# A change to a kernel

A Trainium2 kernel in Tile for eight cores. Each change is traced through the code before it is run; then its result is given, and at the end why.

## The inputs

From the reference program:

~~~python
kernel_name = 'mk_adaln_d1_jaxref_r8_71baa8'
_drawn_inputs = setup_float32
def setup_float32(seed: int=0):
    np.random.seed(seed)
    _w = jnp.asarray
    def _L0_attn_setup():
        import jax, jax.numpy as jnp
        import numpy as np
        HIDDEN = 256
        KEY = 256
        EPS = 1e-05
        key = jax.random.key(0)
        k1, k2, k3 = jax.random.split(key, 3)
        B, S = (4, 256)
        x = jax.random.normal(k1, (B, S, HIDDEN), dtype=jnp.float32)
        bq = 1.0 / np.sqrt(HIDDEN)
        qkv = jax.random.uniform(k2, (HIDDEN, KEY * 3), minval=-bq, maxval=bq, dtype=jnp.float32)
        bo = 1.0 / np.sqrt(KEY)
        o_proj = jax.random.uniform(k3, (KEY, HIDDEN), minval=-bo, maxval=bo, dtype=jnp.float32)
        gamma = jnp.ones((HIDDEN,), dtype=jnp.float32)
        beta = jnp.zeros((HIDDEN,), dtype=jnp.float32)
        return {'x': x, 'qkv': qkv, 'o_proj': o_proj, 'gamma': gamma, 'beta': beta}
    _L0_attn_in = _L0_attn_setup()
    def _L0_ffn_setup():
        import jax, jax.numpy as jnp
        import numpy as np
        TOP_K = 4
        key = jax.random.key(0)
        ks = jax.random.split(key, 8)
        B, S, D, E, H, HS = (2, 256, 256, 16, 128, 512)
        scaled = lambda k, shape, fan: jax.random.normal(k, shape, jnp.float32) * fan ** (-0.5)
        return {'x': jax.random.normal(ks[0], (B, S, D), jnp.float32), 'w_router': scaled(ks[1], (D, E), D), 'we1': scaled(ks[2], (E, D, H), D), 'we3': scaled(ks[3], (E, D, H), D), 'we2': scaled(ks[4], (E, H, D), H), 'ws1': scaled(ks[5], (D, HS), D), 'ws3': scaled(ks[6], (D, HS), D), 'ws2': scaled(ks[7], (HS, D), HS)}
    _L0_ffn_in = _L0_ffn_setup()
    _L0_c = _w((lambda *s: np.random.randn(*s).astype(np.float32) * 0.05)(2, 256))
    _L0_wmod = _w((lambda *s: np.random.randn(*s).astype(np.float32) * 0.05)(256, 6 * 256) * 256 ** (-0.5))
    _d = {'L0_attn_x': _L0_attn_in['x'], 'L0_attn_qkv': _L0_attn_in['qkv'], 'L0_attn_o_proj': _L0_attn_in['o_proj'], 'L0_attn_gamma': _L0_attn_in['gamma'], 'L0_attn_beta': _L0_attn_in['beta'], 'L0_ffn_w_router': _L0_ffn_in['w_router'], 'L0_ffn_we1': _L0_ffn_in['we1'], 'L0_ffn_we3': _L0_ffn_in['we3'], 'L0_ffn_we2': _L0_ffn_in['we2'], 'L0_ffn_ws1': _L0_ffn_in['ws1'], 'L0_ffn_ws3': _L0_ffn_in['ws3'], 'L0_ffn_ws2': _L0_ffn_in['ws2'], 'L0_c': _L0_c, 'L0_wmod': _L0_wmod}
    _x0 = _d['L0_attn_x']
    _d['L0_attn_x'] = jax.random.normal(jax.random.fold_in(jax.random.key(0), 1), (2, 1024, 256), dtype=_x0.dtype)
    del _x0
    return _d
def setup_float32(seed=0):
    import zlib
    import numpy as np
    out = dict(_drawn_inputs(seed))
    spreads = {'L0_attn_gamma': (1.0, 0.6), 'L0_attn_beta': (0.0, 0.8)}
    factors = {'L0_attn_qkv': 5.127,
     'L0_attn_o_proj': 5.288,
     'L0_ffn_w_router': 3.585,
     'L0_ffn_we1': 3.366,
     'L0_ffn_we3': 3.273,
     'L0_ffn_we2': 3.227,
     'L0_ffn_ws1': 7.321,
     'L0_ffn_ws3': 6.899,
     'L0_ffn_ws2': 6.845}
    for name, (base, spread) in spreads.items():
        noise = np.random.default_rng([zlib.crc32(name.encode()), seed]).standard_normal(out[name].shape)
        drawn = base * np.exp(spread * noise) if base else spread * noise
        out[name] = jnp.asarray(drawn.astype(out[name].dtype))
    for name, factor in factors.items():
        out[name] = (out[name] * factor).astype(out[name].dtype)
    return out
def setup_inputs():
    return {k: jnp.asarray(v).astype(jnp.bfloat16) for k, v in setup_float32(0).items()}
~~~

## The kernel

This version passes the check below. Lines that stand in the diff are not repeated here, as marked.

~~~python
# ... lines 1 to 14 stand in the diff
def input_shard_spec():
    return {"L0_attn_x": ("core_a", None, None), "L0_c": ("core_a", None)}
def mask_table():
    t = np.zeros((4, 128, 512), np.float32)
    p = np.arange(128)
    for j in range(4):
        for m in range(4):
            ok = (j ^ m) <= j
            bad = (p[None, :] > p[:, None]) | ((p[None, :] == p[:, None]) & (not ok))
            t[j, :, 128 * m : 128 * m + 128] = np.where(bad, NEG, 0.0)
    return t.astype(ml_dtypes.bfloat16)
# ... lines 26 to 33 stand in the diff
def kernel(tc, ins, outs):
    nc = tc.nc
    out = outs[0]
    x = ins["L0_attn_x"]
# ... lines 38 to 53 stand in the diff
        tc.psum_pool(name="ps", bufs=1) as pp,
    ):
        s.preload_act_table_set("natural_log_exp_and_others")
        T = lambda shape, dt, name: sb.tile(shape, dt, name=name)
        PB = lambda name: pp.tile([128, 512], F32, name=name, tag="b", bufs=6)
        PH = lambda name, dt=F16: pp.tile([128, 1024], dt, name=name, tag="b", bufs=6)
        cT = T([128, 2], BF, "cT")
        s.dma_start(out=cT[:], in_=ins["L0_c"][0].rearrange("(k c) -> k c", c=2))
# ... lines 62 to 68 stand in the diff
        wmod = T([128, 2, 1536], BF, "wmod")
        wmv = ins["L0_wmod"].rearrange("(k c) n -> k c n", c=2)
        s.dma_start(out=wmod[:, :, 0:512], in_=wmv[:, :, 0:512])
        ident = T([128, 128], BF, "ident")
        s.dma_start(out=ident[:], in_=ident_d[:, :])
        qkv = T([128, 2, 768], BF, "qkv")
        sy.dma_start(out=qkv[:], in_=ins["L0_attn_qkv"].rearrange("(c k) n -> k c n", c=2))
        gb_ = T([128, 2, 2], BF, "gb_")
        sy.dma_start(out=gb_[:, 0], in_=ins["L0_attn_gamma"].rearrange("(c k) -> k c", c=2))
        sy.dma_start(out=gb_[:, 1], in_=ins["L0_attn_beta"].rearrange("(c k) -> k c", c=2))
        wo = T([128, 2, 256], BF, "wo")
        sy.dma_start(out=wo[:], in_=ins["L0_attn_o_proj"].rearrange("(c k) n -> k c n", c=2))
        sy.dma_start(out=wmod[:, :, 512:1536], in_=wmv[:, :, 512:1536])
        wr = T([128, 2, 16], BF, "wr")
        ws1 = T([128, 2, 512], BF, "ws1")
        ws3 = T([128, 2, 512], BF, "ws3")
        ws2 = T([128, 4, 256], BF, "ws2")
        w1 = T([128, 16, 2, 128], BF, "w1")
# ... lines 87 to 182 stand in the diff
            for w in range(3):
                tp = PH("wtp", BF)
                tv = tp[:, 0:512].rearrange("p (b d) -> p b d", b=2)
                for b in range(2):
                    for c in range(2):
                        t.transpose(
                            tv[:, b, 128 * c : 128 * c + 128],
                            qkv[:, c, 256 * w + 128 * b : 256 * w + 128 * b + 128], ident[:],
                        )
                s.activation(wT[:, w], tv, AF.Copy)
            mm = T([128, 2, 256], F16, "mm")
            mp = PB("mp")
            mpv = mp[:].rearrange("p (c e) -> p c e", c=2)
            for c in range(2):
                for b in range(2):
                    t.matmul(mpv[:, c], lhsT=wT[:, 0, b, 128 * c : 128 * c + 128], rhs=wT[:, 1, b], start=b == 0, stop=b == 1)
            for c in range(2):
                s.activation(mm[:, c], mpv[:, c], AF.Copy, scale=gbf[:, 0, c : c + 1])
            bps = PB("bps")
            for i, off in enumerate((0, 512)):
                for b in range(2):
                    for c in range(2):
                        t.matmul(
                            bps[:, 2 * i + b : 2 * i + b + 1],
                            lhsT=qkv[:, c, off + 128 * b : off + 128 * b + 128], rhs=gb_[:, 1, c : c + 1],
# ... lines 208 to 214 stand in the diff
                    t.matmul(
# ... lines 216 to 241 stand in the diff
                    t.matmul(psg[:, 256 * i : 256 * i + 256], lhsT=scB[:, c], rhs=wmod[:, c, off : off + 256], start=c == 0, stop=c == 1)
            gg = T([128, 2, 256], F32, "gg")
            gs = T([128, 512], F32, "gs")
            gab = T([128, 512], F32, "gab")
            s.activation(gab[:], psg[:], AF.Abs, scale=2.0)
# ... lines 247 to 296 stand in the diff
                for c in range(2):
                    t.matmul(
                        sp[:].rearrange("p (m i) -> p m i", m=4), lhsT=qT[:, c, 128 * qt : 128 * qt + 128],
                        rhs=zT[:, :, kh, c], start=c == 0, stop=c == 1 and not masked,
# ... lines 301 to 317 stand in the diff
                    i = 0
                    for idx, kh in parts:
                        for m in range(4):
# ... lines 321 to 360 stand in the diff
            m8 = T([128, 2, 8], F32, "m8")
            nm = T([128, 2], F32, "nm")
            lr = T([128, 2, 20], F32, "lr")
            ex = T([128, 2, 2, 16], F32, "ex")
# ... lines 365 to 371 stand in the diff
                    t.matmul(rp[:, 0:16], lhsT=h2[:, k, c], rhs=wr[:, c], start=c == 0, stop=c == 1)
                v.tensor_copy(lg[:, k, 0:16], rp[:, 0:16])
                v.max(m8[:, k], lg[:, k, 0:16])
# ... lines 375 to 428 stand in the diff
                        dst = phys_of(arm, 0)
# ... lines 430 to 443 stand in the diff
~~~

## The check

Each version is built for the chip and then run in the instruction-level simulator with its race detector on. The run must end, and the outputs must be finite and agree with the reference within bounds. A version can fail by a data race, a semaphore race, a deadlock, NaN or inf, wrong values, a read of memory that it has not written, or a refusal by the build. The simulator fills memory that was never written with NaN and refuses most reads of bytes that still belong to an earlier tile. Tile gives a tile its slot at its first write; tiles of one tag take their slots in the order in which the code first writes them, while other ready work may be reordered; a deadlock over slots is found when the kernel is built. The race detector takes semaphore waits and drains, with what follows from them, as order. Queue order serves between TensorE's matmuls and transposes, except in the row-tile case below; on another engine it does not order a compute instruction's write after an earlier compute instruction's read, whatever the distance. It also counts as data races, when nothing orders them, two engines on one PSUM bank and 32-partition quadrant, reads included; two matmuls from different row tiles of one tiling mode into one bank and quadrant; and two Pool instructions in which different Q7 cores both read or both write the same 16 partitions, the cores being counted from each operand's start partition. A wait on an engine's compute instruction covers its earlier compute instructions. Most reads of SBUF or PSUM bytes last written under another tensor's name are refused, padding included.

## Change 1, to the kernel above

~~~diff
--- before.py
+++ after.py
@@ -1,14 +1,15 @@
 import ml_dtypes
 import numpy as np
+import concourse.bass as bass
 from concourse import mybir
 from concourse.libnrt import PhysicalAddress, get_dma_mask_from_physical, logical_to_physical_core_id
 BF = mybir.dt.bfloat16
 F16 = mybir.dt.float16
 F32 = mybir.dt.float32
-I32 = mybir.dt.int32
 AF = mybir.ActivationFunctionType
 ALU = mybir.AluOpType
 AX = mybir.AxisListType
+ENG = mybir.EngineType
 NEG = -1e30
 EPS = 1e-5
 NARM = 512
@@ -26,8 +27,10 @@
 def phys_of(arm, rank):
     lg = arm.logical - arm.logical % 8 + rank
     return logical_to_physical_core_id(lg, arm.node_id_4, trn_type="TRN2")
-def engines(src, dst, n):
-    free = get_dma_mask_from_physical(src, dst)
+def engines(src, dsts, n):
+    free = 0xFFFF
+    for d in dsts:
+        free &= get_dma_mask_from_physical(src, d)
     mine = [e for e in range(16) if free >> e & 1][:n]
     assert len(mine) == n
     return sum(1 << e for e in mine)
@@ -38,16 +41,13 @@
     v, s, t, g, sy = nc.vector, nc.scalar, nc.tensor, nc.gpsimd, nc.sync
     ident_d = nc.inline_tensor(np.eye(128).astype(ml_dtypes.bfloat16), name="ident_tab")
     mask_d = nc.inline_tensor(mask_table(), name="mask_tab")
-    def after(inst, dep, why):
-        tc.add_manual_dep(
-            inst.ins, dep.ins.name,
-            mybir.DependencyInfo(mybir.DependencyClass.Sync, mybir.DependencyReason.DATA), reason=why,
-        )
-    def behind(inst, dep, why):
-        tc.add_manual_dep(
-            inst.ins, dep.ins.name,
-            mybir.DependencyInfo(mybir.DependencyClass.NoSync, mybir.DependencyReason.DATA), reason=why,
-        )
+    cw_d = [nc.dram_tensor(f"cw_dram{k}", [16, 128], BF) for k in range(2)]
+    def dep(inst, on, cls, why):
+        tc.add_manual_dep(inst.ins, on.ins.name, mybir.DependencyInfo(cls, mybir.DependencyReason.DATA), reason=why)
+    def after(inst, on, why):
+        dep(inst, on, mybir.DependencyClass.Sync, why)
+    def behind(inst, on, why):
+        dep(inst, on, mybir.DependencyClass.NoSync, why)
     with (
         tc.sbuf_pool(name="sb", bufs=1) as sb,
         tc.sbuf_pool(name="wk", bufs=3) as wk,
@@ -62,7 +62,7 @@
         xq = T([128, 2, 256], BF, "xq")
         xv = x[0].rearrange("(k p j) d -> j p k d", p=128, j=4)
         masks = T([128, 512], BF, "masks")
-        for arm in tc.SwitchCoreId([mybir.EngineType.SP], n=128):
+        for arm in tc.SwitchCoreId([ENG.SP], n=128):
             j = arm.logical % 4
             sy.dma_start(out=xq[:], in_=xv[j])
             sy.dma_start(out=masks[:], in_=mask_d[j])
@@ -87,96 +87,74 @@
         w3 = T([128, 16, 2, 128], BF, "w3")
         w2 = T([128, 16, 256], BF, "w2")
         sy.dma_start(out=wr[:], in_=ins["L0_ffn_w_router"].rearrange("(k c) n -> k c n", c=2))
-        sy.dma_start(out=ws1[:], in_=ins["L0_ffn_ws1"].rearrange("(k c) n -> k c n", c=2))
-        sy.dma_start(out=ws3[:], in_=ins["L0_ffn_ws3"].rearrange("(k c) n -> k c n", c=2))
-        sy.dma_start(out=ws2[:], in_=ins["L0_ffn_ws2"].rearrange("(n p) d -> p n d", p=128))
         fin = T([128, 8, 2, 256], BF, "fin")
         g.memset(fin[:], 0.0)
         zT = T([128, 4, 2, 2, 128], F16, "zT")
         zn = T([128, 4, 2, 256], F16, "zn")
         eps = T([128, 1], F32, "eps")
+        one = T([128, 1], F32, "one")
+        lg = T([128, 2, 20], F32, "lg")
         v.memset(eps[:], EPS)
-        one = T([128, 1], F32, "one")
         v.memset(one[:], 1.0)
-        e1 = T([128, 2], F32, "e1")
-        s.activation(e1[:], cT[:], AF.Exp, scale=-1.0)
-        v.tensor_scalar(e1[:], e1[:], 1.0, None, op0=ALU.add)
-        v.reciprocal(e1[:], e1[:])
-        scT = T([128, 2], BF, "scT")
-        v.tensor_tensor(scT[:], e1[:], cT[:], op=ALU.mult)
-        scB = T([128, 2, 128], BF, "scB")
-        v.tensor_copy(scB[:], scT[:].unsqueeze(2).to_broadcast([128, 2, 128]))
-        ps0 = PB("ps0")
-        for c in range(2):
-            t.matmul(ps0[:], lhsT=scB[:, c], rhs=wmod[:, c, 0:512], start=c == 0, stop=c == 1)
-        c1 = T([128, 256], F16, "c1")
-        sa = T([128, 256], F16, "sa")
-        s.activation(c1[:], ps0[:, 256:512], AF.Identity, bias=one[:])
-        s.activation(sa[:], ps0[:, 0:256], AF.Copy)
-        st = T([128, 2, 6], F32, "st")
-        mv = T([128, 2, 2], F32, "mv")
-        rs = T([128, 2], F32, "rs")
-        xm = T([128, 2, 256], F16, "xm")
-        h = T([128, 2, 256], F16, "h")
-        st2 = T([128, 2, 6], F32, "st2")
-        mv2 = T([128, 2, 2], F32, "mv2")
-        rs2 = T([128, 2], F32, "rs2")
-        nb2 = T([128, 2], F32, "nb2")
-        id16 = T([128, 128], F16, "id16")
-        g.tensor_copy(id16[:], ident[:])
-        def rstd(dst, var):
-            s.activation(dst, var, AF.Ln, bias=eps[:])
-            return s.activation(dst, dst, AF.Exp, scale=-0.5)
-        for k in range(2):
-            v.bn_stats(st[:, k], xq[:, k])
-            v.bn_aggr(mv[:, k], st[:, k])
-        for k in range(2):
-            rstd(rs[:, k : k + 1], mv[:, k, 1:2])
-        for k in range(2):
-            v.scalar_tensor_tensor(xm[:, k], xq[:, k], mv[:, k, 0:1], c1[:], op0=ALU.subtract, op1=ALU.mult)
-        for k in range(2):
-            v.scalar_tensor_tensor(h[:, k], xm[:, k], rs[:, k : k + 1], sa[:], op0=ALU.mult, op1=ALU.add)
-            v.bn_stats(st2[:, k], h[:, k])
-            v.bn_aggr(mv2[:, k], st2[:, k])
-        for k in range(2):
-            rstd(rs2[:, k : k + 1], mv2[:, k, 1:2])
+        v.memset(lg[:], NEG)
         with tc.collective(
-            replica_groups=[list(range(8))], shared_outs=[zT[:, 1:4], zn[:, 1:4], fin[:, 1:8]], sems=4
+            replica_groups=[list(range(8))], shared_outs=[zT[:, 1:4], zn[:, 1:4], fin[:, 1:8]], sems=6
         ) as cc:
-            zsem, fsem = cc.sems[0:2], cc.sems[2:4]
-            evacs = []
+            zsem, fsem = cc.sems[0:4], cc.sems[4:6]
+            e1 = T([128, 2], F32, "e1")
+            scT = T([128, 2], BF, "scT")
+            scB = T([128, 2, 128], BF, "scB")
+            s.activation(e1[:], cT[:], AF.Exp, scale=-1.0)
+            v.tensor_scalar(e1[:], e1[:], 1.0, None, op0=ALU.add)
+            v.reciprocal(e1[:], e1[:])
+            v.tensor_tensor(scT[:], e1[:], cT[:], op=ALU.mult)
+            v.tensor_copy(scB[:], scT[:].unsqueeze(2).to_broadcast([128, 2, 128]))
+            ps0 = PB("ps0")
+            for c in range(2):
+                t.matmul(ps0[:], lhsT=scB[:, c], rhs=wmod[:, c, 0:512], start=c == 0, stop=c == 1)
+            c1 = T([128, 256], F16, "c1")
+            sa = T([128, 256], F16, "sa")
+            s.activation(c1[:], ps0[:, 256:512], AF.Identity, bias=one[:])
+            s.activation(sa[:], ps0[:, 0:256], AF.Copy)
+            st = T([128, 2, 6], F32, "st")
+            mv = T([128, 2, 2], F32, "mv")
+            rs = T([128, 2], F32, "rs")
+            xm = T([128, 2, 256], F16, "xm")
+            h = T([128, 2, 256], F16, "h")
+            st2 = T([128, 2, 6], F32, "st2")
+            mv2 = T([128, 2, 2], F32, "mv2")
+            rs2 = T([128, 2], F32, "rs2")
+            nb2 = T([128, 2], F32, "nb2")
+            id16 = T([128, 128], F16, "id16")
+            g.tensor_copy(id16[:], ident[:])
+            def rstd(dst, var):
+                s.activation(dst, var, AF.Ln, bias=eps[:])
+                return s.activation(dst, dst, AF.Exp, scale=-0.5)
+            for k in range(2):
+                v.bn_stats(st[:, k], xq[:, k])
+                v.bn_aggr(mv[:, k], st[:, k])
+                rstd(rs[:, k : k + 1], mv[:, k, 1:2])
+            v.scalar_tensor_tensor(xm[:, 0], xq[:, 0], mv[:, 0, 0:1], c1[:], op0=ALU.subtract, op1=ALU.mult)
+            v.scalar_tensor_tensor(h[:, 0], xm[:, 0], rs[:, 0:1], sa[:], op0=ALU.mult, op1=ALU.add)
+            v.bn_stats(st2[:, 0], h[:, 0])
+            v.bn_aggr(mv2[:, 0], st2[:, 0])
+            rstd(rs2[:, 0:1], mv2[:, 0, 1:2])
+            v.scalar_tensor_tensor(xm[:, 1], xq[:, 1], mv[:, 1, 0:1], c1[:], op0=ALU.subtract, op1=ALU.mult)
             v.tensor_scalar(zn[:, 0, 0], h[:, 0], mv2[:, 0, 0:1], rs2[:, 0:1], op0=ALU.subtract, op1=ALU.mult)
-            v.scalar_tensor_tensor(nb2[:, 0:1], mv2[:, 1, 0:1], -1.0, rs2[:, 1:2], op0=ALU.mult, op1=ALU.mult)
-            s.activation(zn[:, 0, 1], h[:, 1], AF.Identity, bias=nb2[:, 0:1], scale=rs2[:, 1:2])
-            for k in range(2):
+            v.scalar_tensor_tensor(h[:, 1], xm[:, 1], rs[:, 1:2], sa[:], op0=ALU.mult, op1=ALU.add)
+            v.bn_stats(st2[:, 1], h[:, 1])
+            v.bn_aggr(mv2[:, 1], st2[:, 1])
+            rstd(rs2[:, 1:2], mv2[:, 1, 1:2])
+            v.tensor_scalar(zn[:, 0, 1], h[:, 1], mv2[:, 1, 0:1], rs2[:, 1:2], op0=ALU.subtract, op1=ALU.mult)
+            def z_transpose(k):
                 ztp = PH("ztp")
                 for c in range(2):
                     t.transpose(ztp[:, 128 * c : 128 * c + 128], zn[:, 0, k, 128 * c : 128 * c + 128], id16[:])
-                evacs.append(v.tensor_copy(zT[:, 0, k], ztp[:, 0:256].rearrange("p (c i) -> p c i", c=2)))
-            for arm in tc.SwitchCoreId([mybir.EngineType.Pool], n=NARM):
-                r = arm.logical % 8
-                me = arm.pa.phys
-                for buf, sem in ((zT, zsem[0]), (zn, zsem[1])):
-                    for m in range(1, 4):
-                        dst = phys_of(arm, r ^ m)
-                        pa = PhysicalAddress.from_phys(dst)
-                        cc.remote_dma(
-                            buf[:, m], buf[:, 0], remote_sem=sem, pid=pa.pnc, routing_id=pa.rid,
-                            dma_engine_mask=engines(me, dst, 16),
-                        )
-            cc.wait_inc(zsem[0], 48, acquire=[zT[:, 1:4]])
-            cc.wait_inc(zsem[1], 48, acquire=[zn[:, 1:4]])
-            for q in range(2):
-                es = slice(8 * q, 8 * q + 8)
-                for w, nm in ((w1, "L0_ffn_we1"), (w3, "L0_ffn_we3")):
-                    d = sy.dma_start(out=w[:, es], in_=ins[nm][es].rearrange("e (k c) h -> k e c h", c=2))
-                    after(d, evacs[1], "weights behind the exchange")
-                d = sy.dma_start(out=w2[:, es], in_=ins["L0_ffn_we2"][es].rearrange("e h d -> h e d"))
-                after(d, evacs[1], "weights behind the exchange")
+                return v.tensor_copy(zT[:, 0, k], ztp[:, 0:256].rearrange("p (c i) -> p c i", c=2))
             gbf = T([128, 2, 2], F32, "gbf")
-            v.tensor_copy(gbf[:], gb_[:])
+            g.tensor_copy(gbf[:], gb_[:])
             gk = T([128, 2], F32, "gk")
-            v.tensor_scalar(gk[:], gbf[:, 0], 1.0 / 16.0, None, op0=ALU.mult)
+            g.tensor_scalar(gk[:], gbf[:, 0], 1.0 / 16.0, None, op0=ALU.mult)
             wo16 = T([128, 2, 256], F16, "wo16")
             g.tensor_copy(wo16[:], wo[:])
             wT = T([128, 3, 2, 256], F16, "wT")
@@ -208,7 +186,7 @@
                             start=c == 0, stop=c == 1,
                         )
             bqv = T([128, 4], F16, "bqv")
-            v.tensor_copy(bqv[:], bps[:, 0:4])
+            s.activation(bqv[:], bps[:, 0:4], AF.Copy)
             qbp = PB("qbp")
             for c in range(2):
                 for b in range(2):
@@ -216,26 +194,41 @@
                         qbp[:, c : c + 1], lhsT=wT[:, 1, b, 128 * c : 128 * c + 128], rhs=bqv[:, b : b + 1],
                         start=b == 0, stop=b == 1,
                     )
+            evacs = [z_transpose(k) for k in range(2)]
+            for arm in tc.SwitchCoreId([ENG.Pool], n=NARM):
+                r = arm.logical % 8
+                me = arm.pa.phys
+                to = [phys_of(arm, r ^ m) for m in range(1, 4)]
+                for i, (buf, k) in enumerate(((zT, 0), (zT, 1), (zn, 0), (zn, 1))):
+                    dsts = []
+                    for m in range(1, 4):
+                        pa = PhysicalAddress.from_phys(to[m - 1])
+                        dsts.append(bass.Dst(buf[:, m, k], rid=pa.rid, pnc=pa.pnc, write_sem=zsem[i].sem))
+                    cc.remote_dma_fused(
+                        [bass.RemoteDMATransfer(dma_engine_mask=engines(me, to, 16), srcs=[buf[:, 0, k]], dsts=dsts)]
+                    )
+            for i, (buf, k) in enumerate(((zT, 0), (zT, 1), (zn, 0), (zn, 1))):
+                cc.wait_inc(zsem[i], 48, acquire=[buf[:, 1:4, k]])
+            def weights(o, i):
+                after(sy.dma_start(out=o, in_=i), evacs[1], "weights behind the exchange")
+            weights(ws1[:], ins["L0_ffn_ws1"].rearrange("(k c) n -> k c n", c=2))
+            weights(ws3[:], ins["L0_ffn_ws3"].rearrange("(k c) n -> k c n", c=2))
+            for q in range(2):
+                es = slice(8 * q, 8 * q + 8)
+                for w, nm in ((w1, "L0_ffn_we1"), (w3, "L0_ffn_we3")):
+                    weights(w[:, es], ins[nm][es].rearrange("e (k c) h -> k e c h", c=2))
+            weights(ws2[:], ins["L0_ffn_ws2"].rearrange("(n p) d -> p n d", p=128))
+            weights(w2[:], ins["L0_ffn_we2"].rearrange("e h d -> h e d"))
             qb = T([128, 2], F32, "qb")
             v.tensor_tensor(qb[:], qbp[:, 0:2], gk[:], op=ALU.mult)
-            bvB = T([128, 2, 128], F16, "bvB")
-            v.tensor_copy(bvB[:], bqv[:, 2:4].unsqueeze(2).to_broadcast([128, 2, 128]))
-            bvp = PB("bvp")
-            for b in range(2):
-                t.matmul(bvp[:, 0:256], lhsT=bvB[:, b], rhs=wo16[:, b], start=b == 0, stop=b == 1)
-            bvo = T([128, 256], F32, "bvo")
-            s.activation(bvo[:], bvp[:, 0:256], AF.Copy)
             qT = T([128, 2, 256], F16, "qT")
             for k in range(2):
                 qp = PB("qp")
                 for c in range(2):
                     for d in range(2):
                         t.matmul(qp[:, 128 * c : 128 * c + 128], lhsT=mm[:, d, 128 * c : 128 * c + 128], rhs=zT[:, 0, k, d], start=d == 0, stop=d == 1)
-                for c in range(2):
-                    s.activation(
-                        qT[:, c, 128 * k : 128 * k + 128], qp[:, 128 * c : 128 * c + 128], AF.Identity,
-                        bias=qb[:, c : c + 1], scale=gk[:, c : c + 1],
-                    )
+                s.activation(qT[:, 0, 128 * k : 128 * k + 128], qp[:, 0:128], AF.Identity, bias=qb[:, 0:1], scale=gk[:, 0:1])
+                v.tensor_scalar(qT[:, 1, 128 * k : 128 * k + 128], qp[:, 128:256], gk[:, 1:2], qb[:, 1:2], op0=ALU.mult, op1=ALU.add)
             psg = PB("psg")
             for i, off in enumerate((512, 1280)):
                 for c in range(2):
@@ -247,50 +240,53 @@
             v.tensor_scalar(gs[:], psg[:], 0.0, 0.5, op0=ALU.is_ge, op1=ALU.subtract)
             v.scalar_tensor_tensor(gg[:].rearrange("p i n -> p (i n)"), gab[:], 0.5, gs[:], op0=ALU.max, op1=ALU.mult)
             ga, gbm = gg[:, 0], gg[:, 1]
+            vo = T([128, 2, 256], F16, "vo")
+            vp = PB("vp")
+            vpv = vp[:].rearrange("p (c e) -> p c e", c=2)
+            for c in range(2):
+                for b in range(2):
+                    t.matmul(vpv[:, c], lhsT=wT[:, 2, b, 128 * c : 128 * c + 128], rhs=wo16[:, b], start=b == 0, stop=b == 1)
+            for c in range(2):
+                v.scalar_tensor_tensor(vo[:, c], vpv[:, c], gbf[:, 0, c : c + 1], ga, op0=ALU.mult, op1=ALU.mult)
+            bvB = T([128, 2, 128], F16, "bvB")
+            g.tensor_copy(bvB[:], bqv[:, 2:4].unsqueeze(2).to_broadcast([128, 2, 128]))
+            bvp = PB("bvp")
+            for b in range(2):
+                t.matmul(bvp[:, 0:256], lhsT=bvB[:, b], rhs=wo16[:, b], start=b == 0, stop=b == 1)
+            bvo = T([128, 256], F32, "bvo")
+            s.activation(bvo[:], bvp[:, 0:256], AF.Copy)
             psb = PB("psb")
             for i, off in enumerate((768, 1024)):
-                for cc_ in range(2):
+                for c_ in range(2):
                     for c in range(2):
                         t.matmul(
-                            psb[:, 2 * i + cc_ : 2 * i + cc_ + 1],
-                            lhsT=wmod[:, c, off + cc_ : off + 256 : 2], rhs=scT[:, c : c + 1],
+                            psb[:, 2 * i + c_ : 2 * i + c_ + 1],
+                            lhsT=wmod[:, c, off + c_ : off + 256 : 2], rhs=scT[:, c : c + 1],
                             start=c == 0, stop=c == 1,
                         )
             sbc = T([128, 2, 2], F32, "sbc")
-            v.tensor_copy(sbc[:, 0], psb[:, 0:2])
-            v.tensor_scalar(sbc[:, 1], psb[:, 2:4], 1.0, None, op0=ALU.add)
-            vo = T([128, 2, 256], F16, "vo")
-            vp = PB("vp")
-            vpv = vp[:].rearrange("p (c e) -> p c e", c=2)
-            for c in range(2):
-                for b in range(2):
-                    t.matmul(vpv[:, c], lhsT=wT[:, 2, b, 128 * c : 128 * c + 128], rhs=wo16[:, b], start=b == 0, stop=b == 1)
-            for c in range(2):
-                v.scalar_tensor_tensor(vo[:, c], vpv[:, c], gbf[:, 0, c : c + 1], ga, op0=ALU.mult, op1=ALU.mult)
+            s.activation(sbc[:, 0], psb[:, 0:2], AF.Copy)
+            s.activation(sbc[:, 1], psb[:, 2:4], AF.Identity, bias=one[:])
             base = T([128, 2, 256], F32, "base")
             for k in range(2):
                 g.tensor_tensor(base[:, k], h[:, k], bvo[:], op=ALU.add)
                 g.tensor_tensor(base[:, k], base[:, k], ga, op=ALU.mult)
                 g.tensor_tensor(base[:, k], base[:, k], xq[:, k], op=ALU.add)
-            sel = T([128, 16, 128], BF, "sel")
-            g.tensor_copy(sel[:], ident[:, 0:16].unsqueeze(2).to_broadcast([128, 16, 128]))
-            cwb = T([128, 2, 128], BF, "cwb")
-            g.memset(cwb[:], 0.0)
-            lg = T([128, 2, 20], F32, "lg")
-            v.memset(lg[:], NEG)
-            mx = T([128, 3], F32, "mx")
-            nmx = T([128, 2], F32, "nmx")
+            rgb = T([128, 256], F32, "rgb")
+            nmx = T([128, 4], F32, "nmx")
             sm = T([128, 3], F32, "sm")
             rsum = T([128, 2], F32, "rsum")
             pn = T([128, 3, 4, 128], F16, "pn")
             pT = T([128, 3, 4, 128], F16, "pT")
             x1 = T([128, 2, 256], F32, "x1")
-            x1h = T([128, 2, 256], F16, "x1h")
+            x1g = T([128, 2, 256], F16, "x1g")
             st3 = T([128, 2, 6], F32, "st3")
             mv3 = T([128, 2, 2], F32, "mv3")
+            rs3 = T([128, 2], F32, "rs3")
             oT = T([128, 2, 2, 128], F16, "oT")
             xh = T([128, 2, 256], F16, "xh")
             h2 = T([128, 2, 2, 128], BF, "h2")
+            last_exp = []
             def scores(idx, qt, kh):
                 sp = PB("sp")
                 masked = qt == kh
@@ -301,17 +297,16 @@
                     )
                 if masked:
                     t.matmul(sp[:], lhsT=ident[:], rhs=masks[:], start=False, stop=True)
-                v.reduce_max(mx[:, idx : idx + 1], sp[:], axis=AX.X)
+                v.reduce_max(nmx[:, idx : idx + 1], sp[:], axis=AX.X, negate=True)
                 return sp
-            last_exp = []
-            def exps(idx, k, sp):
-                s.activation(pn[:, idx].rearrange("p m i -> p (m i)"), sp[:], AF.Exp, bias=nmx[:, k : k + 1], accum_out=sm[:, idx : idx + 1])
+            def exps(idx, bias, sp):
+                s.activation(pn[:, idx].rearrange("p m i -> p (m i)"), sp[:], AF.Exp, bias=bias, accum_out=sm[:, idx : idx + 1])
             def p_tr(idx):
                 tp = PH("ptp")
                 for m in range(4):
                     t.transpose(tp[:, 128 * m : 128 * m + 128], pn[:, idx, m], id16[:])
                 v.tensor_copy(pT[:, idx].rearrange("p m i -> p (m i)"), tp[:, 0:512])
-            def attn_out(k, parts):
+            def pv(k, parts):
                 op = PB("op")
                 n = 4 * len(parts)
                 for c in range(2):
@@ -321,40 +316,42 @@
                             t.matmul(op[:, 128 * c : 128 * c + 128], lhsT=zn[:, m, kh, 128 * c : 128 * c + 128], rhs=pT[:, idx, m], start=i == 0, stop=i == n - 1)
                             i += 1
                 s.activation(oT[:, k].rearrange("p c i -> p (c i)"), op[:, 0:256], AF.Copy)
+            def proj(k):
                 pr = PB("pr")
                 for c in range(2):
                     t.matmul(pr[:, 0:256], lhsT=oT[:, k, c], rhs=vo[:, c], start=c == 0, stop=c == 1)
                 v.scalar_tensor_tensor(x1[:, k], pr[:, 0:256], rsum[:, k : k + 1], base[:, k], op0=ALU.mult, op1=ALU.add)
                 v.bn_stats(st3[:, k], x1[:, k])
                 v.bn_aggr(mv3[:, k], st3[:, k])
-                rs3 = wk.tile([128, 1], F32, name="rs3", tag="rs3")
-                last_exp.append(rstd(rs3[:], mv3[:, k, 1:2]))
-                v.tensor_scalar(xh[:, k], x1[:, k], mv3[:, k, 0:1], rs3[:], op0=ALU.subtract, op1=ALU.mult)
+                last_exp.append(rstd(rs3[:, k : k + 1], mv3[:, k, 1:2]))
+                v.tensor_scalar(xh[:, k], x1[:, k], mv3[:, k, 0:1], rs3[:, k : k + 1], op0=ALU.subtract, op1=ALU.mult)
+            def ln2(k):
                 hp = PH("hp")
                 for c in range(2):
                     t.transpose(hp[:, 128 * c : 128 * c + 128], xh[:, k, c:256:2], id16[:])
                 s.activation(h2[:, k, 0], hp[:, 0:128], AF.Identity, bias=sbc[:, 0, 0:1], scale=sbc[:, 1, 0:1])
                 v.tensor_scalar(h2[:, k, 1], hp[:, 128:256], sbc[:, 1, 1:2], sbc[:, 0, 1:2], op0=ALU.mult, op1=ALU.add)
-                g.tensor_copy(x1h[:, k], x1[:, k])
+                g.tensor_tensor(x1g[:, k], x1[:, k], rgb[:], op=ALU.mult)
             sp0 = scores(0, 0, 0)
-            v.tensor_scalar(nmx[:, 0:1], mx[:, 0:1], -1.0, None, op0=ALU.mult)
-            exps(0, 0, sp0)
-            p_tr(0)
-            v.reciprocal(rsum[:, 0:1], sm[:, 0:1])
+            exps(0, nmx[:, 0:1], sp0)
             sp1 = scores(1, 1, 0)
             sp2 = scores(2, 1, 1)
-            mm1 = T([128, 1], F32, "mm1")
-            v.tensor_tensor(mm1[:], mx[:, 1:2], mx[:, 2:3], op=ALU.max)
-            v.tensor_scalar(nmx[:, 1:2], mm1[:], -1.0, None, op0=ALU.mult)
-            exps(1, 1, sp1)
-            exps(2, 1, sp2)
+            v.tensor_tensor(nmx[:, 3:4], nmx[:, 1:2], nmx[:, 2:3], op=ALU.min)
+            p_tr(0)
+            exps(1, nmx[:, 3:4], sp1)
+            exps(2, nmx[:, 3:4], sp2)
+            v.reciprocal(rsum[:, 0:1], sm[:, 0:1])
+            pv(0, [(0, 0)])
             p_tr(1)
+            proj(0)
             p_tr(2)
             ss = T([128, 1], F32, "ss")
             v.tensor_tensor(ss[:], sm[:, 1:2], sm[:, 2:3], op=ALU.add)
             v.reciprocal(rsum[:, 1:2], ss[:])
-            attn_out(0, [(0, 0)])
-            attn_out(1, [(1, 0), (2, 1)])
+            pv(1, [(1, 0), (2, 1)])
+            ln2(0)
+            proj(1)
+            v.reciprocal(rgb[:], gbm)
             silu_tab = s.preload_act_table_set("silu_and_others")
             for i in last_exp:
                 behind(silu_tab, i, "the last exponential")
@@ -365,7 +362,10 @@
             en = T([128, 2, 2, 16], F32, "en")
             cw = T([128, 2, 16], F32, "cw")
             cs = T([128, 2], F32, "cs")
-            cwT = T([128, 2, 128], BF, "cwT")
+            cwb = T([128, 2, 16], BF, "cwb")
+            cwT = T([16, 2, 128], BF, "cwT")
+            cwe = T([128, 2, 16, 128], BF, "cwe")
+            gt = T([128, 2, 5, 512], BF, "gt")
             def router(k):
                 rp = PB("rp")
                 for c in range(2):
@@ -375,54 +375,53 @@
                 v.tensor_scalar(nm[:, k : k + 1], m8[:, k, 0:1], -0.5, None, op0=ALU.mult)
                 v.memset(m8[:, k, 4:8], NEG)
                 v.match_replace(lr[:, k], m8[:, k], lg[:, k], 2 * NEG)
-                behind(s.activation(ex[:, k, 0], lg[:, k, 0:16], AF.Tanh, bias=nm[:, k : k + 1], scale=0.5), silu_tab, 'table')
-                behind(s.activation(ex[:, k, 1], lr[:, k, 0:16], AF.Tanh, bias=nm[:, k : k + 1], scale=0.5), silu_tab, 'table')
+                behind(s.activation(ex[:, k, 0], lg[:, k, 0:16], AF.Tanh, bias=nm[:, k : k + 1], scale=0.5), silu_tab, "table")
+                behind(s.activation(ex[:, k, 1], lr[:, k, 0:16], AF.Tanh, bias=nm[:, k : k + 1], scale=0.5), silu_tab, "table")
                 v.tensor_scalar(en[:, k], ex[:, k], -1.0, 1.0, op0=ALU.mult, op1=ALU.add)
                 v.reciprocal(en[:, k], en[:, k])
                 v.scalar_tensor_tensor(en[:, k], ex[:, k], 1.0, en[:, k], op0=ALU.add, op1=ALU.mult)
                 v.tensor_tensor(cw[:, k], en[:, k, 0], en[:, k, 1], op=ALU.subtract)
                 v.reduce_sum(cs[:, k : k + 1], cw[:, k], axis=AX.X)
                 v.reciprocal(cs[:, k : k + 1], cs[:, k : k + 1])
-                v.tensor_scalar(cwb[:, k, 0:16], cw[:, k], cs[:, k : k + 1], 0.8, op0=ALU.mult, op1=ALU.mult)
+                v.tensor_scalar(cwb[:, k], cw[:, k], cs[:, k : k + 1], 0.8, op0=ALU.mult, op1=ALU.mult)
+            def spread(k):
                 ctp = PH("ctp", BF)
-                t.transpose(ctp[:, 0:128], cwb[:, k], ident[:])
-                v.tensor_copy(cwT[:, k], ctp[:, 0:128])
-            def experts(k):
-                acc = pp.tile([128, 512], F32, name="acc", tag="acc", bufs=2)
-                for blk in range(5):
-                    ap_, bp_ = PB("ap_"), PB("bp_")
+                t.transpose(ctp[0:16, 0:128], cwb[:, k], ident[:])
+                v.tensor_copy(cwT[:, k], ctp[0:16, 0:128])
+                sy.dma_start(out=cw_d[k][:, :], in_=cwT[:, k])
+                sy.dma_start(
+                    out=cwe[:, k].rearrange("p e i -> p (e i)"),
+                    in_=cw_d[k][:, :].rearrange("e i -> (e i)").unsqueeze(0).to_broadcast([128, 2048]),
+                )
+            def up(k, blk):
+                ap_, bp_ = PB("ap_"), PB("bp_")
+                for ps, sw, ew in ((ap_, ws1, w1), (bp_, ws3, w3)):
                     for o in range(4):
                         e = 4 * (blk - 1) + o
                         for c in range(2):
-                            lw = ws1[:, c, 128 * o : 128 * o + 128] if blk == 0 else w1[:, e, c]
-                            t.matmul(ap_[:, 128 * o : 128 * o + 128], lhsT=lw, rhs=h2[:, k, c], start=c == 0, stop=c == 1)
-                    for o in range(4):
-                        e = 4 * (blk - 1) + o
-                        for c in range(2):
-                            lw = ws3[:, c, 128 * o : 128 * o + 128] if blk == 0 else w3[:, e, c]
-                            t.matmul(bp_[:, 128 * o : 128 * o + 128], lhsT=lw, rhs=h2[:, k, c], start=c == 0, stop=c == 1)
-                    sl = wk.tile([128, 512], BF, name="sl", tag="sl")
-                    behind(s.activation(sl[:], ap_[:], AF.Silu), silu_tab, 'table')
-                    gt = wk.tile([128, 512], BF, name="gt", tag="gt")
-                    if blk == 0:
-                        v.scalar_tensor_tensor(gt[:], bp_[:], 0.2, sl[:], op0=ALU.mult, op1=ALU.mult)
-                        router(k)
-                    else:
-                        wp_ = PB("wp_")
-                        for o in range(4):
-                            t.matmul(wp_[:, 128 * o : 128 * o + 128], lhsT=sel[:, 4 * (blk - 1) + o], rhs=cwT[:, k], start=True, stop=True)
-                        cwe = wk.tile([128, 512], BF, name="cwe", tag="cwe")
-                        s.activation(cwe[:], wp_[:], AF.Copy)
-                        tg = wk.tile([128, 512], BF, name="tg", tag="tg")
-                        v.tensor_tensor(tg[:], bp_[:], sl[:], op=ALU.mult)
-                        v.tensor_tensor(gt[:], tg[:], cwe[:], op=ALU.mult)
-                    for o in range(4):
-                        w = ws2[:, o] if blk == 0 else w2[:, 4 * (blk - 1) + o]
-                        t.matmul(acc[:, 0:256], lhsT=gt[:, 128 * o : 128 * o + 128], rhs=w, start=blk == 0 and o == 0, stop=blk == 4 and o == 3)
-                y = wk.tile([128, 256], F16, name="y", tag="y")
-                v.tensor_tensor(y[:], acc[:, 0:256], gbm, op=ALU.mult)
-                v.tensor_tensor(fin[:, 0, k], y[:], x1h[:, k], op=ALU.add)
-                for arm in tc.SwitchCoreId([mybir.EngineType.Pool], n=NARM):
+                            lw = sw[:, c, 128 * o : 128 * o + 128] if blk == 0 else ew[:, e, c]
+                            t.matmul(ps[:, 128 * o : 128 * o + 128], lhsT=lw, rhs=h2[:, k, c], start=c == 0, stop=c == 1)
+                sl = wk.tile([128, 512], BF, name="sl", tag="sl")
+                behind(s.activation(sl[:], ap_[:], AF.Silu), silu_tab, "table")
+                if blk == 0:
+                    v.scalar_tensor_tensor(gt[:, k, 0], bp_[:], 0.2, sl[:], op0=ALU.mult, op1=ALU.mult)
+                else:
+                    v.tensor_tensor(gt[:, k, blk], bp_[:], sl[:], op=ALU.mult)
+            accs = [pp.tile([128, 512], F32, name="acc", tag="acc", bufs=2) for _ in range(2)]
+            def down(k, blk):
+                if blk:
+                    v.tensor_tensor(
+                        gt[:, k, blk], gt[:, k, blk],
+                        cwe[:, k, 4 * blk - 4 : 4 * blk].rearrange("p e i -> p (e i)"), op=ALU.mult,
+                    )
+                for o in range(4):
+                    w = ws2[:, o] if blk == 0 else w2[:, 4 * (blk - 1) + o]
+                    t.matmul(accs[k][:, 0:256], lhsT=gt[:, k, blk, 128 * o : 128 * o + 128], rhs=w, start=blk == 0 and o == 0, stop=False)
+                if blk == 4:
+                    t.matmul(accs[k][:, 0:256], lhsT=id16[:], rhs=x1g[:, k], start=False, stop=True)
+            def send(k):
+                v.tensor_tensor(fin[:, 0, k], accs[k][:, 0:256], gbm, op=ALU.mult)
+                for arm in tc.SwitchCoreId([ENG.Pool], n=NARM):
                     r = arm.logical % 8
                     me = arm.pa.phys
                     if r:
@@ -430,14 +429,36 @@
                         pa = PhysicalAddress.from_phys(dst)
                         cc.remote_dma(
                             fin[:, r, k], fin[:, 0, k], remote_sem=fsem[k], pid=pa.pnc, routing_id=pa.rid,
-                            dma_engine_mask=engines(me, dst, 8),
+                            dma_engine_mask=engines(me, [dst], 8),
                         )
                     else:
                         cc.wait_inc(fsem[k], 56, acquire=[fin[:, 1:8, k]])
-            experts(0)
             ov = out.rearrange("b (k p j) d -> p b k j d", p=128, j=4)
-            for b in range(2):
-                sy.dma_start(out=ov[:, b, 0], in_=fin[:, 4 * b : 4 * b + 4, 0])
-            experts(1)
-            for b in range(2):
-                sy.dma_start(out=ov[:, b, 1], in_=fin[:, 4 * b : 4 * b + 4, 1])
+            def store(k):
+                for b in range(2):
+                    sy.dma_start(out=ov[:, b, k], in_=fin[:, 4 * b : 4 * b + 4, k])
+            up(0, 0)
+            router(0)
+            up(0, 1)
+            ln2(1)
+            up(0, 2)
+            up(0, 3)
+            spread(0)
+            up(0, 4)
+            up(1, 0)
+            router(1)
+            up(1, 1)
+            up(1, 2)
+            down(0, 0)
+            up(1, 3)
+            spread(1)
+            down(1, 0)
+            up(1, 4)
+            for blk in range(1, 5):
+                down(0, blk)
+            send(0)
+            for blk in range(1, 5):
+                down(1, blk)
+            store(0)
+            send(1)
+            store(1)
~~~

### Trace

1. The diff in order.
   - Imports: `bass` and `ENG` arrive, `I32` goes. `engines` takes a list of destinations. `cw_d` adds two DRAM tensors of [16, 128] BF. `dep` is factored out.
   - Setup: the loads of `ws1`, `ws3` and `ws2` move later. `lg` is allocated and memset early. The collective takes `sems=6`, with `zsem` 4 and `fsem` 2.
   - Norm 1 is unrolled per `k` and moves inside the collective. `z_transpose` moves after the `qbp` matmuls.
   - Exchange: one fused send per half buffer, on `zsem[0..3]`.
   - `gbf`, `gk` and `bvB` move to Pool; `bqv` and `sbc` move to ScalarE.
   - Attention: `nmx` is [128, 4] and negated by the reduction. `attn_out` splits into `pv`, `proj` and `ln2`. New tiles are `rgb` and `x1g`; `rs3` moves from `wk` to `sb` as [128, 2].
   - Router: `cwb` is [128, 2, 16], `cwT` is [16, 2, 128], and `cwe` is filled through DRAM.
   - Experts: split into `up`, `down` and `send`, with `gt` [128, 2, 5, 512] and two `accs` on tag "acc".

2. Exchange counts. For each of four (buffer, k) pairs, a core sends to three destinations `r ^ 1`, `r ^ 2`, `r ^ 3`, each with `write_sem=zsem[i].sem`. Each core therefore receives three writes per semaphore. At 16 each that is 48, which `cc.wait_inc(zsem[i], 48, ...)` expects. Semaphores 0 to 3 each serve one pair, so no wait can be met by another pair's increments. The slot `buf[:, m, k]` at the receiver comes only from rank `r ^ m`. `fsem` is `cc.sems[4:6]`, two entries, each still waiting for 7 × 8 = 56. These counts agree.

3. `engines(me, to, 16)` asserts 16 common free engines. The removed lines asked for 16 from each of the same three destinations one by one and passed, so each mask was full. The intersection of full masks is full, and the assert holds.

4. Do the Pool moves touch PSUM, which the Trainium skill's PSUM page forbids to GpSimd? `gbf` reads `gb_`, `gk` reads `gbf`, and `bvB` reads `bqv`; all are SBUF. `bqv` itself is evacuated by ScalarE, which may read PSUM. `x1g` reads `x1` and `rgb`, both SBUF. Placement is legal.

5. PSUM slots. Tag "b" has 6 banks and "acc" has 2, making 8. `up` holds `ap_` and `bp_`, both drained within the call by Silu and a VectorE multiply. In attention, `sp0` to `sp2`, then `ptp`, `op`, `pr` and `hp` come in code order, and each is evacuated right after its writes. `accs[0]` is first written in `down(0, 0)` and `accs[1]` in `down(1, 0)`, the order of the tile calls. No cycle appears.

6. Accumulation. `down(k, 0)` opens with `start` at `o == 0`; the last matmul, with `id16` and `x1g`, carries `stop=True`. Each group has a bank of its own, so interleaving `down(1, 0)` before `down(0, 1)` clears no bits of the other. The identity product adds `x1g[:, k]` with tokens on output partitions, and `send` multiplies by `gbm`, so the intent is acc × gbm + x1. With `gs` = ±0.5 and `gab` floored at 0.5, |gbm| is at least 0.25, so a proper reciprocal is at most 4 in size and float16 would hold the product.

7. Softmax signs. `reduce_max(..., negate=True)` stores minus the maximum; `min` of columns 1 and 2 into column 3 is minus the larger maximum. The biases are right, and each column is written before its `exps`.

8. Who writes `rgb`, and before which read? The tile is made by `rgb = T([128, 256], F32, "rgb")`. Its sole writer in the diff is `v.reciprocal(rgb[:], gbm)`. Its reader is the last line of `ln2`: `g.tensor_tensor(x1g[:, k], x1[:, k], rgb[:], op=ALU.mult)`. Trips in issue order:
   - `pv(1, ...)` does not touch `rgb`.
   - `ln2(0)` reads all 256 columns of `rgb` into `x1g[:, 0]`.
   - `proj(1)` does not touch it.
   - `v.reciprocal(rgb[:], gbm)` writes it.
   - Later, `ln2(1)`, between `up(0, 1)` and `up(0, 2)`, reads it.

   The second read is served. The first is not.

9. Could scheduling bring the reciprocal ahead of `ln2(0)`? Its input `gbm` is ready long before, since `gg` is computed before `base`. But dependencies follow the traced access history: the earlier traced access is a read by Pool, the later one a write by VectorE. That yields a write-after-read edge, which holds the reciprocal behind the Pool multiply. The edge runs the wrong way for the value, so a reordering that would save the read is excluded.

10. Could the unprinted lines write `rgb`? They are unchanged lines of the earlier version, which has no `rgb`; the name first appears in an added line. The body between the allocation and `ln2(0)` is printed apart from unchanged gaps in `scores` and `pv`. So `ln2(0)` reads bytes never written under that name; the tile does not even have its slot yet, since a slot comes with the first write. If read as raw memory the bytes are NaN fill, which would enter `x1g[:, 0]`, then `accs[0]` and `fin`.

11. The remaining places. `spread` transposes a [128, 16] slice into `ctp[0:16, 0:128]` and copies 16 partitions into `cwT`, matching `cw_d[k]` of [16, 128]. The broadcast read of 2048 elements fills 16 × 128 of `cwe`. Both transfers are on `sy`, and queue order alone would not order the read after the write, per the Trainium skill's DMA page, so this rests on Tile tracking the DRAM tensor. `down(0, 1)` comes after `spread(0)` and `down(1, 1)` after `spread(1)`; `gt[:, k, blk]` is written by `up` before `down` in every case, for instance `up(1, 4)` before `down(1, 4)`.

12. Weighing. Counts, banks, signs and operand placement close. The one certain fault is the call `ln2(0)` placed before `v.reciprocal(rgb[:], gbm)`, met on every schedule, before any expert work. It should show as a read of memory never written, at the Pool multiply into `x1g[:, 0]`; NaN in the output would only be its later consequence. The DRAM round trip is at most a possible fault and comes later.

Verdict before the run: it reads memory that it has not written, or goes out of bounds (chance of passing: 3 in 100).

### Result

The version read memory that it had not written, or went out of bounds.

~~~text
concourse.bass_interp.WorkerFailure: Worker process crashed during simulation: 3 (exit code 1), 4 (exit code 1), 5 (exit code 1), 6 (exit code 1), 7 (exit code 1), 8 (exit code 1)
Worker 3 raised RuntimeError: Attempt to read data for sbuf tensor rgb_2626 (id: 57) accessed memory that's uninitialized
(The other workers' errors are in this exception's `raised`, and on stderr.)
~~~

## Trying a fix

Steps 8 to 10 found this fault. The message's sbuf tensor rgb_2626 is the tile `rgb`, and its uninitialized bytes are those that the Pool multiply in `ln2(0)` reads. Worker 3's line carries these names; the other workers' errors are not shown.

~~~diff
--- before.py
+++ after.py
@@ -350,7 +350,7 @@
             v.reciprocal(rsum[:, 1:2], ss[:])
             pv(1, [(1, 0), (2, 1)])
+            v.reciprocal(rgb[:], gbm)
             ln2(0)
             proj(1)
-            v.reciprocal(rgb[:], gbm)
             silu_tab = s.preload_act_table_set("silu_and_others")
             for i in last_exp:
~~~

With the reciprocal traced first, both `ln2` calls read written bytes, and Tile adds the wait from VectorE to Pool. Its input `gbm` is complete much earlier, and no tile or bank is added, so space and slot order stay as they were. The remaining risk is mainly code that the crash hid: the DRAM round trip in `spread` and the float16 rounding of `x1g`. The counts and shapes agree, so a pass is likely. Chance of passing: 85 in 100.

The patched version passed the check.

The run confirms that issuing `v.reciprocal(rgb[:], gbm)` ahead of `ln2(0)` is enough for the check; the patched version was not run on a chip. It cures the fault: the only order added is the one the value needs. It gives up no part of the change, though VectorE now issues the reciprocal ahead of its own work in `ln2(0)`. Directly after the allocation of `rgb`, where `gbm` already exists, is another place for it.

## Why change 1 failed

Where Tile orders the accesses, a read that needs a value computed on this core must follow a write of the same bytes in program order, for Tile takes its dependencies from the order of the traced accesses and never turns a later write into the source of an earlier read. The check's refusal of unwritten memory and the description of Tile give this rule. Before the change `g.tensor_copy(x1h[:, k], x1[:, k])` stood in that place and needed no reciprocal.

A chip would be harmed too (not run): `x1g[:, 0]` would be formed from whatever the bytes held, then enter `accs[0]` through the `id16` matmul and reach the output.

The trace in hindsight. The verdict was right. Step 8 decided it by listing the calls around the reciprocal in issue order; step 9 closed the escape through reordering, and step 10 excluded another writer.

Step 5 says that each tile "is evacuated right after its writes". `sp1` in fact stays live while `scores(2, 1, 1)` and `p_tr(0)` run, before `exps(1, nmx[:, 3:4], sp1)` reads it. No cycle follows: `sp1`, `sp2` and `ptp` take 3 of the 6 banks.

Step 10 says that the body is printed apart from gaps in `scores` and `pv`. The lines missing there from the diff stand under "The kernel", and none of them writes `rgb`, so its conclusion holds.

Step 11 left the DRAM round trip through `cw_d` resting on Tile's tracking. The patched version keeps those lines and passed, so that doubt is settled for the check.

To carry over. When a rewrite splits a stage into helper functions and interleaves their calls, take each new tile a helper reads and confirm that its writer stands before the first call, not merely before a later one.
